# A change to a kernel

A Trainium2 kernel in Tile for eight cores. Each change is traced through the code before it is run; then its result is given, and at the end why.

## The inputs

From the reference program:

~~~python
kernel_name = 'mk_recurrent_d1_jaxref_r4_bee71b'
~~~

The reference program's inputs, by name, type and shape, before any split over the cores:

~~~text
L0_attn_x: bfloat16 [8, 512, 512]
L0_attn_W_in: bfloat16 [2048, 512]
L0_attn_conv_w: bfloat16 [1024, 1, 4]
L0_attn_conv_b: bfloat16 [1024]
L0_attn_W_x: bfloat16 [33, 1024]
L0_attn_A_log: bfloat16 [1024, 16]
L0_attn_dt_bias: bfloat16 [1024]
L0_attn_out_W: bfloat16 [512, 1024]
L0_attn_D: bfloat16 [1024]
L0_ffn_ln1_w: bfloat16 [512]
L0_ffn_ln2_w: bfloat16 [512]
L0_ffn_Wq: bfloat16 [512, 512]
L0_ffn_Wk: bfloat16 [512, 512]
L0_ffn_Wv: bfloat16 [512, 512]
L0_ffn_Wo: bfloat16 [512, 512]
L0_ffn_A: bfloat16 [512, 16]
L0_ffn_B: bfloat16 [16, 2048]
L0_ffn_W_in_base: bfloat16 [2048, 512]
L0_ffn_W_up_base: bfloat16 [2048, 512]
L0_ffn_W_down: bfloat16 [512, 2048]
~~~

## The kernel

This version passes the check below. Parts that the changes do not touch are left out, as marked.

~~~python
import contextlib
import concourse.bass as bass
import concourse.tile as tile
from concourse import mybir
F32 = mybir.dt.float32
BF = mybir.dt.bfloat16
OP = mybir.AluOpType
ACT = mybir.ActivationFunctionType
AX = mybir.AxisListType
GROUP = [list(range(8))]
def input_shard_spec():
    return {"L0_attn_x": (("core_a", "core_b", "hbm"), None, None)}
def kernel(tc, ins, outs):
    nc = tc.nc
    out = outs[0]
    x_in = ins["L0_attn_x"]
    PE, DVE, SC, GP, SP = nc.tensor, nc.vector, nc.scalar, nc.gpsimd, nc.sync
    TC = 64
    NCH = 512 // TC
    NSTEP = NCH * 4
    NEG = -1e30
    SAFE = 60.0
    with contextlib.ExitStack() as es:
        cp = es.enter_context(tc.sbuf_pool(name="cp", bufs=1))
        wp = es.enter_context(tc.sbuf_pool(name="wp", bufs=2))
        pmm = es.enter_context(tc.psum_pool(name="pmm", bufs=4))
        parg = es.enter_context(tc.psum_pool(name="parg", bufs=1))
        es.enter_context(tc.manual_schedule())
        pend = []
        live = [0]
        done = set()
        def pop1():
            n, fn, key, _ = pend.pop(0)
            fn()
            done.add(key)
            live[0] -= n
        def mm_tile(shape, dt=F32):
            while live[0] >= 4:
                if pend:
                    pop1()
                else:
                    late.pop(0)()
            live[0] += 1
            return pmm.tile(shape, dt, name="mm", tag="mm")
        def after(fn, key=None, n=1, act=False):
            pend.append((n, fn, key, act))
        def need(*keys):
            while any(k in keys for _, _, k, _ in pend):
                pop1()
        def flush():
            while pend:
                pop1()
        late = []
        HALF = "half"
        def after2(act_fn, dve_fn, key=None):
            def second():
                dve_fn()
                live[0] -= 1
                done.add(key)
            def first():
                if act_fn is not None:
                    act_fn()
                late.append(second)
            pend.append((0, first, None, True))
        def half_start():
            todo = late[:]
            late.clear()
            for fn in todo:
                fn()
            flush()
        def t1k(dt=BF, shape=(128, 512)):
            return wp.tile(list(shape), dt, name="t1k", tag="t1k", bufs=5)
        def t1p():
            return wp.tile([128, 512], BF, name="t1p", tag="t1p", bufs=3)
        x_sb = cp.tile([128, 4, 512], BF, name="x_sb")
        xv = x_in[0].rearrange("(tt p) d -> p tt d", p=128)
        SP.dma_start(out=x_sb[:, 0, :], in_=xv[:, 0, :])
        cw = cp.tile([128, 8, 4], BF, name="cw")
        SC.dma_start(out=cw[:], in_=ins["L0_attn_conv_w"][:, 0, :].rearrange("(j p) k -> p j k", p=128))
        winx = cp.tile([128, 4, 1024], BF, name="winx", tag="W0")
        winz = cp.tile([128, 4, 1024], BF, name="winz", tag="W1")
# ... lines 82 to 84 left out
        wx_n = cp.tile([33, 1024], BF, name="wx_n", tag="qk")
        SC.dma_start(out=wx_n[:], in_=ins["L0_attn_W_x"][:, :])
        al = wp.tile([128, 8, 16], BF, name="al", bufs=1)
        SC.dma_start(out=al[:], in_=ins["L0_attn_A_log"][:, :].rearrange("(j g) s -> g j s", g=128))
        cbm = cp.tile([128, 1024], BF, name="cbm", tag="w2")
        DVE.memset(cbm[:], 0.0)
        SC.dma_start(out=cbm[0:1, :], in_=ins["L0_attn_conv_b"][:].unsqueeze(0))
        dtb = wp.tile([128, 8], BF, name="dtb", bufs=1)
        SC.dma_start(out=dtb[:], in_=ins["L0_attn_dt_bias"][:].rearrange("(p j) -> p j", p=128))
        dcol = cp.tile([128, 8], BF, name="dcol")
        SP.dma_start(out=x_sb[:, 1:4, :], in_=xv[:, 1:4, :])
        SP.dma_start(out=dcol[:], in_=ins["L0_attn_D"][:].rearrange("(j p) -> p j", p=128))
        ln1 = cp.tile([128, 4], BF, name="ln1")
        ln2 = cp.tile([128, 4], BF, name="ln2")
        SP.dma_start(out=ln1[:], in_=ins["L0_ffn_ln1_w"][:].rearrange("(k p) -> p k", p=128))
        SP.dma_start(out=ln2[:], in_=ins["L0_ffn_ln2_w"][:].rearrange("(k p) -> p k", p=128))
        lnf = cp.tile([128, 2, 4], F32, name="lnf")
        setup = cp.tile([128, 3, 128], F32, name="setup")
        identf = setup[:, 0, :]
        ident = cp.tile([128, 128], BF, name="ident")
        GP.memset(identf, 1.0)
        GP.affine_select(out=identf, in_=identf, compare_op=OP.is_equal, fill=0.0, base=0,
                         pattern=[[-1, 128]], channel_multiplier=1)
        GP.tensor_copy(ident[:], identf)
        negm = cp.tile([128, 128], BF, name="negm")
# ... lines 110 to 112 left out
        negt = cp.tile([128, 128], BF, name="negt")
# ... lines 114 to 117 left out
        ones = cp.tile([128, 128], BF, name="ones")
# ... lines 119 to 121 left out
        xs = cp.tile([128, 8, 515], BF, name="xs", tag="B1")
        DVE.memset(xs[:, :, 0:3], 0.0)
        abuf = []
        for i in range(3):
            a = cp.tile([128, 32, TC], F32, name=f"abuf{i}")
            DVE.memset(a[:, :, 0:1], 0.0)
            abuf.append(a)
        mlo = cp.tile([128, 1], F32, name="mlo")
        DVE.tensor_reduce(mlo[:], setup[:, 0, 1::32], AX.X, OP.add)
        maskj = cp.tile([128, 8], F32, name="maskj")
        maskh = cp.tile([128, 8], BF, name="maskh")
        DVE.tensor_reduce(maskj[:], identf.rearrange("p (s j) -> p j s", j=8), AX.X, OP.add)
        DVE.tensor_scalar(maskh[:], maskj[:], 0.5, None, OP.mult)
        cmz = cp.tile([128, 66 * 32], BF, name="cmz")
        mv = cp.tile([128, 4, 2], F32, name="mv")
        rs = cp.tile([128, 2, 4], F32, name="rs")
        mhalf = cp.tile([128, 2, 4], F32, name="mhalf")
        DVE.memset(mhalf[:], -0.5)
        xnT = cp.tile([128, 4, 512], BF, name="xnT", tag="xnT")
        h1T = cp.tile([128, 4, 512], BF, name="h1T")
        bm = h1T[:].rearrange("p k t -> p (k t)")
        h2T = cp.tile([128, 4, 512], BF, name="h2T")
        def ln_stats(lo, hi):
            for tt in range(lo, hi):
                st = wp.tile([128, 6], F32, name="st")
                DVE.bn_stats(st[:], x_sb[:, tt, :])
                DVE.bn_aggr(mv[:, tt, :], st[:])
            DVE.tensor_scalar(rs[:, 0, lo:hi], mv[:, lo:hi, 1], 1e-5, None, OP.add)
            DVE.tensor_scalar(rs[:, 1, lo:hi], mv[:, lo:hi, 1], 1.0 + 1e-6, 1e-11, OP.mult, OP.add)
            GP.tensor_tensor(rs[:, :, lo:hi], rs[:, :, lo:hi], mhalf[:, :, lo:hi], OP.pow)
        def xn_tile(tt, w):
            xn = t1k()
            DVE.tensor_scalar(xn[:], x_sb[:, tt, :], mv[:, tt, 0:1], rs[:, w, tt:tt + 1], OP.subtract, OP.mult)
            return xn
        def xnT_tile(tt, xn):
            pt = mm_tile([128, 4, 128], BF)
            for k in range(4):
                PE.transpose(pt[:, k, :], xn[:, k * 128:(k + 1) * 128], ident[:])
            after(lambda: DVE.tensor_copy(xnT[:, :, tt * 128:(tt + 1) * 128], pt[:]), "xnT")
        cdiag = cp.tile([128, 8, 4, 128], BF, name="cdiag", tag="B2")
        cwf = cp.tile([128, 8, 4], F32, name="cwf")
        def cdiag_dve(j):
            for k in range(4):
                DVE.tensor_scalar(cdiag[:, j, k, :], ident[:], cwf[:, j, k:k + 1], None, OP.mult)
# ... lines 166 to 181 left out
        e3 = wp.tile([128, 3, 128], BF, name="e3", bufs=1)
# ... lines 183 to 185 left out
        atr = cp.tile([128, 4, 8, 128], BF, name="atr")
        ad = nc.dram_tensor("a_rows", [3, 128, 128], BF)
# ... lines 188 to 191 left out
        ddiag = cp.tile([128, 8, 128], BF, name="ddiag")
        dcf = cp.tile([128, 8], F32, name="dcf")
# ... lines 194 to 198 left out
        wxT = cp.tile([128, 8, 33], BF, name="wxT")
        wrep = cp.tile([128, 2, 8, 128], BF, name="wrep", tag="na")
# ... lines 201 to 216 left out
        dts = wp.tile([128, 1], F32, name="dts", bufs=1)
# ... lines 218 to 221 left out
        dtm = cp.tile([128, 1], F32, name="dtm")
        acol = cp.tile([128, 128], F32, name="acol")
        def dt_consts():
            pm = mm_tile([128, 129])
            PE.matmul(pm[:, 0:1], onesm, dts[:], start=True, stop=True)
            PE.transpose(pm[:, 1:129], efm, identf)
            DVE.tensor_copy(dtm[:], pm[:, 0:1])
            DVE.tensor_scalar(acol[:], pm[:, 1:129], -1.0, None, OP.mult)
            live[0] -= 1
        ln_stats(1, 4)
        xns = [xn_tile(tt, 0) for tt in range(1, 4)]
        scratch = [nc.dram_tensor(f"xsc{c}", [8, 128, TC], BF) for c in range(NCH)]
        sz = cp.tile([128, 8, 512], BF, name="sz")
        st_ = [dict() for _ in range(4)]
        def inproj():
            need("xnT")
            for j in range(8):
                p = mm_tile([128, 384])
                for k in range(4):
                    PE.matmul(p[:], winx[:, k, j * 128:(j + 1) * 128], xnT[:, k, 128:512],
                              start=(k == 0), stop=(k == 3))
                after(lambda j=j, p=p: SC.copy(xs[:, j, 131:515], p[:]), f"xs{j // 4}", act=True)
                yield 0.8
        def zproj(lo, hi):
            need("xnT")
            for j in range(lo, hi):
                p = mm_tile([128, 512])
                for k in range(4):
                    PE.matmul(p[:], winz[:, k, j * 128:(j + 1) * 128], xnT[:, k, :],
                              start=(k == 0), stop=(k == 3))
                th = t1k()
                after2(lambda p=p, th=th: SC.activation(th[:], p[:], ACT.Tanh, scale=0.5),
                       lambda j=j, p=p, th=th: DVE.scalar_tensor_tensor(sz[:, j, :], th[:], 1.0, p[:], OP.add, OP.mult),
                       ("sz", j))
                yield 1.0
        def conv(P):
            xc = cp.tile([128, 8, 128], BF, name=f"xc{P}")
            st_[P]["xc"] = xc
            for jh in range(2):
# ... lines 261 to 270 left out
                def store(ccs):
                    for cc in ccs:
                        SP.dma_start(out=scratch[P * 2 + cc][:, :, :].rearrange("j g t -> g j t"),
                                     in_=xc[:, :, cc * TC:(cc + 1) * TC])
                if P == 0:
                    def c(jh=jh, pf=pf, xo=xo, store=store):
                        SC.activation(xo, pf, ACT.Silu, scale=2.0)
                        if jh == 1:
                            store((0,))
                    after(c)
                else:
                    th = t1k()
                    def d(jh=jh, pf=pf, xo=xo, th=th, store=store):
                        DVE.scalar_tensor_tensor(xo, th[:], 1.0, pf, OP.add, OP.mult)
                        if jh == 1:
                            store((0, 1))
                    after2(lambda pf=pf, th=th: SC.activation(th[:], pf, ACT.Tanh), d, ("xc", P, jh))
                yield 2.0
        def pqs(Ps):
            for P in Ps:
# ... lines 291 to 298 left out
                cb = cp.tile([128, 128], BF, name=f"cb{P}")
                bdt = cp.tile([128, 128], BF, name=f"bdt{P}")
                st_[P].update(cb=cb, bdt=bdt)
                def c2(P, pb, vm):
                    dt = wp.tile([128, 128], F32, name="dt")
                    DVE.tensor_tensor(dt[:], pb[:, 0, :], vm[:], OP.max)
                    dh = wp.tile([128, 128], BF, name="dh")
                    DVE.tensor_copy(dh[:], dt[:])
                    rr = cp.tile([128, 128], BF, name=f"rr{P}")
                    DVE.scalar_tensor_tensor(rr[:], dh[:], mlo[:], dt[:], OP.mult, OP.subtract)
                    DVE.tensor_tensor(st_[P]["bdt"][:], pb[:, 1, :], dt[:], OP.mult)
                    a0 = cp.tile([128, 2, 128], BF, name=f"a0{P}")
                    for cc in range(2):
                        SC.activation(a0[:, cc, :], acol[:], ACT.Exp, scale=dt[:, cc * TC:cc * TC + 1])
                    st_[P].update(rr=rr, a0=a0)
                    st_[P][f"done{P}"] = True
                def c(P=P, pq=pq, cb=cb, c2=c2):
                    vm = wp.tile([128, 128], F32, name="vm")
                    pb = t1k(F32, (128, 2, 128))
                    DVE.tensor_scalar(vm[:], pq[:, 0, :], dtm[:], 30.0, OP.add, OP.min)
                    if P == 0:
                        DVE.tensor_scalar(pb[:, 0, :], pq[:, 0, :], dtm[:], None, OP.add)
                    else:
                        SC.activation(pb[:, 0, :], pq[:, 0, :], ACT.Identity, bias=dtm[:])
                    if P != 3:
                        SC.preload_act_table_set("natural_log_exp_and_others")
                    SC.activation(vm[:], vm[:], ACT.Exp)
                    SC.activation(vm[:], vm[:], ACT.Ln, bias=1.0)
                    SC.copy(pb[:, 1, :], pq[:, 1, :])
                    SC.copy(cb[:], pq[:, 2, :])
                    late.append(lambda: c2(P, pb, vm))
                after(c, f"pq{P}")
                yield 1.6
        us, pas, hs = {}, {}, {}
        def uload(n):
            if n >= NSTEP:
                return
            c, pc = divmod(n, 4)
            if f"done{c // 2}" not in st_[c // 2]:
                run_until(c // 2)
            u = wp.tile([128, 32, TC], BF, name="u", bufs=4)
            SP.dma_start(out=u[:].rearrange("p g t -> p (g t)"),
                         in_=scratch[c][:, pc * 32:(pc + 1) * 32, :].rearrange("j g t -> j (g t)")
                         .unsqueeze(0).to_broadcast([16, 8, 32 * TC]))
            us[n] = u
        def umul(n, e, bs=(0, 1)):
# ... lines 345 to 350 left out
            for b in bs:
                ub = u[:, b * 16:b * 16 + 16, :]
                e.tensor_tensor(ub, ub, st_[P]["bdt"][:, cc * TC:(cc + 1) * TC].unsqueeze(1)
                                .to_broadcast([128, 16, TC]), OP.mult)
            if c > 0 and 1 in bs:
                tmp = wp.tile([128, 32], F32, name="tmp")
                GP.tensor_tensor(tmp[:], st_[P]["a0"][:, cc, gs], hs[c - 1][:, gs, TC - 1], OP.mult)
                GP.tensor_tensor(u[:, :, 0], u[:, :, 0], tmp[:], OP.add)
        def args(n):
            if n >= NSTEP:
                return
            c, pc = divmod(n, 4)
            P, cc = divmod(c, 2)
            pas[n] = [parg.tile([128, 8, TC], F32, name=f"arg{r}") for r in range(4)]
            for q in range(8):
                for r in range(4):
                    PE.matmul(pas[n][r][:, q, :], atr[32 * r:32 * r + 3, pc, q, :],
                              st_[P]["rr"][32 * r:32 * r + 3, cc * TC:(cc + 1) * TC], start=True, stop=True)
        def exps(n, b):
            if n >= NSTEP:
                return
            a = abuf[n % 3]
            for r in (2 * b, 2 * b + 1):
                SC.activation(a[:, r * 8:r * 8 + 8, 1:TC], pas[n][r][:, :, 1:TC], ACT.Exp)
        def scan(n, b):
            c, pc = divmod(n, 4)
            if c not in hs:
                hs[c] = wp.tile([128, 128, TC], BF, name="h")
            lo = pc * 32 + b * 16
            DVE.tensor_tensor_scan(hs[c][:, lo:lo + 16, :].rearrange("p g t -> p (g t)"),
                                   abuf[n % 3][:, b * 16:b * 16 + 16, :].rearrange("p g t -> p (g t)"),
                                   us[n][:, b * 16:b * 16 + 16, :].rearrange("p g t -> p (g t)"),
                                   0.0, OP.mult, OP.add)
        def cmz_write(c):
            P, cc = divmod(c, 2)
            (DVE if c == NCH - 1 else GP).tensor_tensor(cmz[:, 32:32 + 64 * 32].rearrange("p (t x) -> p t x", x=32)[:, :, 0:8],
                              st_[P]["cb"][:, cc * TC:(cc + 1) * TC].unsqueeze(2).to_broadcast([128, TC, 8]),
                              maskh[:].unsqueeze(1).to_broadcast([128, TC, 8]), OP.mult)
        def ycalc(c):
            P, cc = divmod(c, 2)
            S = st_[P]
            cz = cmz
            tsl = slice(cc * TC, (cc + 1) * TC)
            py = mm_tile([128, 4, 128])
            yT = wp.tile([128, 4, 128], BF, name="yT", bufs=1)
            h = hs[c]
            for s in range(4):
                for t4 in range(4):
                    for i in range(4):
                        t = s * 16 + i * 4 + t4
                        o = 32 + 32 * t - 8 * t4
                        PE.matmul(py[32 * i:32 * i + 32, s, :], cz[:, o:o + 32], h[:, :, t],
                                  start=(t4 == 0), stop=(t4 == 3), skip_group_check=True)
            after(lambda: SC.copy(yT[:], py[:]), f"yT{c}", act=True)
            yield 1.8
            yield HALF
            while ("sz", 7) not in done:
                yield HALF
            need(f"yT{c}")
            p2 = mm_tile([128, TC, 8])
            for s in range(4):
                PE.matmul(p2[:, s * 16:s * 16 + 16, :].rearrange("p t j -> p (t j)"), yT[:, s, :], ident[:],
                          start=True, stop=False, skip_group_check=True)
            for j in range(8):
                PE.matmul(p2[:, :, j], ddiag[:, j, :], S["xc"][:, j, tsl], start=False, stop=True,
                          skip_group_check=True)
            szc = sz[:, :, c * TC:(c + 1) * TC]
            after2(None, lambda: DVE.tensor_tensor(szc, p2[:].rearrange("p t j -> p j t"), szc, OP.mult), f"yg{c}")
            yield 0.7
        g2 = cp.tile([128, 4, 512], BF, name="g2", tag="xnT")
        W = {}
        def outproj(t0, n, tag):
            P, o = divmod(t0, 128)
            p = mm_tile([128, 512])
            for j in range(8):
                PE.matmul(p[0:n, :], sz[:, j, t0:t0 + n], W["owT"][:, j, :], start=(j == 0), stop=(j == 7))
            fin = t1k()
            fo = t1k()
            live[0] -= 1
            DVE.tensor_tensor(fin[0:n, :], p[0:n, :], g2[o:o + n, P, :], OP.mult)
            DVE.tensor_tensor(fo[0:n, :], fin[0:n, :], x_sb[o:o + n, P, :], OP.add)
            ev = cp.tile([128, 8, 512], BF, name="ev", tag=tag)
# ... lines 433 to 438 left out
        def out_ready():
            if not pieces:
                return False
            t0, n, _ = pieces[0]
            ks = [f"yg{c}" for c in range(t0 // TC, (t0 + n) // TC)] + [f"g2{t0 // 128}"]
            return all(k in done for k in ks)
        def load_z():
            for q in range(2):
                SP.dma_start_transpose(winz[:, :, q * 512:(q + 1) * 512], W_in[1024 + q * 512:1536 + q * 512, :])
        def load_qk(w):
            if w == 0:
                W["wqkT"] = cp.tile([128, 2, 4, 512], BF, name="wqkT", tag="C1")
            SP.dma_start_transpose(W["wqkT"][:, w, :, :], ins[("L0_ffn_Wq", "L0_ffn_Wk")[w]][:, :])
        def load_vo():
            W["wvo"] = cp.tile([128, 2, 4, 512], BF, name="wvo", tag="C2")
            SP.dma_start(out=W["wvo"][:, 0, :, :], in_=ins["L0_ffn_Wv"][:, :].rearrange("(k p) d -> p k d", p=128))
            SP.dma_start(out=W["wvo"][:, 1, :, :], in_=ins["L0_ffn_Wo"][:, :].rearrange("(k p) d -> p k d", p=128))
            W["am"] = cp.tile([128, 4, 16], BF, name="am")
            SP.dma_start(out=W["am"][:], in_=ins["L0_ffn_A"][:, :].rearrange("(k p) r -> p k r", p=128))
        def htrans():
            xh = xn_tile(0, 1)
            for tt in range(4):
                nxt = xn_tile(tt + 1, 1) if tt < 3 else None
                if tt % 2 == 0:
                    yield HALF
                pt = mm_tile([128, 4, 128], BF)
                for k in range(4):
                    PE.transpose(pt[:, k, :], xh[:, k * 128:(k + 1) * 128], ident[:])
                xh = nxt
                sl = slice(tt * 128, (tt + 1) * 128)
                after(lambda pt=pt, sl=sl: SC.copy(h2T[:, :, sl], pt[:]), "hTa", act=True)
                yield 1.0
            need("hTa")
            yield HALF
            for k in range(4):
                DVE.tensor_scalar(h1T[:, k, :], h2T[:, k, :], lnf[:, 0, k:k + 1], None, OP.mult)
                DVE.tensor_scalar(h2T[:, k, :], h2T[:, k, :], lnf[:, 1, k:k + 1], None, OP.mult)
            W["hT"] = True
        w2 = cp.tile([128, 4, 256], BF, name="w2", tag="w2")
        vw = cp.tile([128, 4, 16, 17], BF, name="vw", tag="na")
        woa = wp.tile([128, 4, 4, 16], BF, name="woa", bufs=1)
        qk = [None]
        def qkproj(w):
            if qk[0] is None:
                qk[0] = cp.tile([128, 2, 4, 512], BF, name="qk", tag="qk")
            for m in range(4):
                p = mm_tile([128, 512])
                for k in range(4):
                    PE.matmul(p[:], W["wqkT"][:, w, k, m * 128:(m + 1) * 128], h1T[:, k, :],
                              start=(k == 0), stop=(k == 3))
                after(lambda m=m, p=p: SC.copy(qk[0][:, w, m, :], p[:]), "qk", act=True)
                yield 1.0
        def woa_stage():
            wvo, am = W["wvo"], W["am"]
            pw = mm_tile([128, 4, 16])
            for e in range(4):
                for o in range(4):
                    PE.matmul(pw[:, e, :], wvo[:, 1, o, e * 128:(e + 1) * 128], am[:, o, :],
                              start=(o == 0), stop=(o == 3))
            GP.memset(woa[:], 0.0)
            GP.memset(vw[:, :, :, 16:17], 1.0)
            def c():
                for i in range(4):
                    SC.copy(woa[32 * i:32 * i + 32, :, i, :], pw[32 * i:32 * i + 32, :, :])
            after(c, "woa", act=True)
            yield 0.7
        def w2_stage():
            need("woa")
            for d in range(4):
                p = mm_tile([128, 4, 64])
                for e in range(4):
                    PE.matmul(p[:, e, :], W["wvo"][:, 0, e, d * 128:(d + 1) * 128],
                              woa[:, e, :, :].rearrange("p h r -> p (h r)"), start=True, stop=True)
                after(lambda d=d, p=p: SC.copy(w2[:, d, :], p[:].rearrange("p e m -> p (e m)")), "w2", act=True)
                yield 0.3
        def vw_stage():
            need("w2")
            for tt in range(4):
                p = mm_tile([128, 256])
                for k in range(4):
                    PE.matmul(p[:], h1T[:, k, tt * 128:(tt + 1) * 128], w2[:, k, :], start=(k == 0), stop=(k == 3))
                after(lambda tt=tt, p=p: SC.copy(vw[:, tt, :, 0:16], p[:].rearrange("p (h r) -> p h r", r=16)), "vw", act=True)
                yield 0.6
        scale = 1.0 / (32.0 ** 0.5)
        na_ = [None]
        def scores(ip, m, pts):
            need("qk")
            for kts in ((0,), (1,), (2, 3)):
                ps = [mm_tile([128, 512]) for _ in range(2)]
                o = 0
                for kt in kts:
                    n = 512 - 128 * kt
                    for i in range(2):
                        rows = slice(32 * (2 * ip + i), 32 * (2 * ip + i) + 32)
                        PE.matmul(ps[i][:, o:o + n], qk[0][rows, 1, m, kt * 128:(kt + 1) * 128],
                                  qk[0][rows, 0, m, kt * 128:512], start=True, stop=False, skip_group_check=True)
                    for i in range(2):
                        PE.matmul(ps[i][:, o:o + 128], ident[:], negm[:], start=False, stop=True,
                                  skip_group_check=True)
                    o += n
                def c(i, p, kts):
                    o = 0
                    for kt in kts:
                        n = 512 - 128 * kt
                        SC.activation(pts[:, i, kt, 0:n], p[:, o:o + n], ACT.Exp, scale=scale)
                        o += n
                    if i == 1 and kts[0] == 2:
                        late.append(lambda: W.update({("pt", ip, m): True}))
                for i in range(2):
                    after(lambda i=i, p=ps[i], kts=kts: c(i, p, kts), ("pt", ip, m), act=True)
                yield 1.0
        def pv(ip, m, pts):
            while ("pt", ip, m) not in W:
                yield HALF
            need("vw")
            p = mm_tile([128, 4, 2, 17])
            for qt in range(4):
                for i in range(2):
                    for kt in range(qt + 1):
                        o = (qt - kt) * 128
                        PE.matmul(p[:, qt, i, :], pts[:, i, kt, o:o + 128], vw[:, kt, m * 4 + 2 * ip + i, :],
                                  start=(kt == 0), stop=(kt == qt))
            def c():
                first = ip == 0 and m == 0
                rec = wp.tile([128, 4, 2], F32, name="rec")
                DVE.reciprocal(rec[:], p[:, :, :, 16])
                dst = acc if first else wp.tile([128, 4, 2, 16], F32, name="atmp", bufs=1)
                DVE.tensor_tensor(dst[:], p[:, :, :, 0:16], rec[:].unsqueeze(3).to_broadcast([128, 4, 2, 16]), OP.mult)
                if not first:
                    DVE.tensor_tensor(acc[:], acc[:], dst[:], OP.add)
            after2(None, c, ("pv", ip, m))
            yield 0.8
        NUP = 11
        def attn_scores():
            prev = []
            f = 0
            for g in range(8):
                ip, m = divmod(g, 4)
                pts = cp.tile([128, 2, 4, 512], BF, name="pts", tag="C2" if g % 2 else "C1")
                if len(prev) == 2:
                    yield from pv(*prev.pop(0))
                for k, cst in enumerate(scores(ip, m, pts)):
                    yield cst
                    if k != 1 and "hmfree" in W and f < NUP:
                        yield from up_f(f)
                        f += 1
                        if f == 10:
                            yield from call(load_w, 0, 0)
                prev.append((ip, m, pts))
            yield from pv(*prev.pop(0))
            yield from ups(f, f + 1)
            yield from pv(*prev.pop(0))
            W["nup"] = f + 1
        def ups(lo, hi):
            for f in range(lo, hi):
                yield from up_f(f)
                if f == 9:
                    yield from call(load_w, 0, 0)
        blk = cp.tile([128, 4, 16], BF, name="blk")
        nmx = cp.tile([16, 2], F32, name="nmx")
        flag = cp.tile([1, 1], mybir.dt.int32, name="flag")
        bmax = cp.tile([1, 1], F32, name="bmax")
        def new_hm(hf):
            if hm[hf] is None:
                hm[hf] = cp.tile([128, 8, 512], BF, name="hm", tag=("B1", "B2")[hf])
        def bound_stream():
            while "vw" not in W or "hmfree" not in W:
                yield HALF
            new_hm(1)
            GP.memset(blk[:], 0.0)
            for m in range(4):
                for i in range(4):
                    GP.memset(blk[32 * i:32 * i + 32, m, 4 * m + i:4 * m + i + 1], 1.0)
            for w in range(2):
                for mh in range(2):
                    late.append(lambda w=w, mh=mh: SC.activation(hm[1][:, w * 4 + mh * 2:w * 4 + mh * 2 + 2, :],
                                                                 qk[0][:, w, mh * 2:mh * 2 + 2, :], ACT.Square))
                    yield HALF
            for w in range(2):
                pb = mm_tile([16, 512])
                for m in range(4):
                    PE.matmul(pb[:], blk[:, m, :], hm[1][:, w * 4 + m, :], start=(m == 0), stop=(m == 3))
                after2(None, lambda w=w, pb=pb: DVE.tensor_reduce(nmx[:, w:w + 1], pb[:], AX.X, OP.max))
                yield 0.9
                yield HALF
            late.append(lambda: late.append(lambda: DVE.tensor_tensor(nmx[:, 0:1], nmx[:, 0:1], nmx[:, 1:2], OP.mult)))
            yield from halves(3)
            pf = mm_tile([1, 16])
            PE.matmul(pf[:], nmx[:, 0:1], identf[0:16, 0:16], start=True, stop=True)
            def c():
                DVE.tensor_reduce(bmax[:], pf[:], AX.X, OP.max)
                DVE.tensor_scalar(flag[:], bmax[:], (SAFE / scale) ** 2, None, OP.is_le)
            after2(None, c)
            yield 0.1
            yield from halves(2)
            W["bound"] = True
        def true_max_attention():
            half_start()
            half_start()
            safe = nc.values_load(flag[0:1, 0:1], min_val=0, max_val=1)
            with tc.If(safe < 1):
                for m in range(4):
                    for i in range(4):
                        rows = slice(32 * i, 32 * i + 32)
                        for qt in range(4):
                            n = (qt + 1) * 128
                            p = pmm.tile([128, 512], F32, name="mm", tag="mm")
                            if qt:
                                PE.matmul(p[:, 0:n - 128], qk[0][rows, 0, m, n - 128:n], qk[0][rows, 1, m, 0:n - 128],
                                          start=True, stop=True, skip_group_check=True)
                            PE.matmul(p[:, n - 128:n], qk[0][rows, 0, m, n - 128:n], qk[0][rows, 1, m, n - 128:n],
                                      start=True, stop=False, skip_group_check=True)
                            PE.matmul(p[:, n - 128:n], ident[:], negt[:], start=False, stop=True,
                                      skip_group_check=True)
                            mx = wp.tile([128, 1], F32, name="mx", bufs=1)
                            DVE.tensor_reduce(mx[:], p[:, 0:n], AX.X, OP.max)
                            DVE.tensor_scalar(mx[:], mx[:], -scale, None, OP.mult)
                            pr = t1k()
                            SC.activation(pr[:, 0:n], p[:, 0:n], ACT.Exp, scale=scale, bias=mx[:])
                            pt = pmm.tile([128, 4, 128], BF, name="mm", tag="mm")
                            for kt in range(qt + 1):
                                PE.transpose(pt[:, kt, :], pr[:, kt * 128:(kt + 1) * 128], ident[:])
                            prT = t1k()
                            DVE.tensor_copy(prT[:, 0:n], pt[:, 0:qt + 1, :].rearrange("p k t -> p (k t)"))
                            po = pmm.tile([128, 17], F32, name="mm", tag="mm")
                            for kt in range(qt + 1):
                                PE.matmul(po[:], prT[:, kt * 128:(kt + 1) * 128], vw[:, kt, m * 4 + i, :],
                                          start=(kt == 0), stop=(kt == qt))
                            rec = wp.tile([128, 4, 2], F32, name="rec")
                            DVE.reciprocal(rec[:, 0, 0:1], po[:, 16:17])
                            if m == 0 and i == 0:
                                DVE.tensor_scalar(acc[:, qt, 0, :], po[:, 0:16], rec[:, 0, 0:1], None, OP.mult)
                                DVE.memset(acc[:, qt, 1, :], 0.0)
                            else:
                                DVE.scalar_tensor_tensor(acc[:, qt, 0, :], po[:, 0:16], rec[:, 0, 0:1],
                                                         acc[:, qt, 0, :], OP.mult, OP.add)
        acc = cp.tile([128, 4, 2, 16], F32, name="acc")
        at = cp.tile([128, 4, 16], F32, name="at")
        md = cp.tile([128, 4, 16], BF, name="md")
        hac = cp.tile([128, 4, 16], F32, name="hac")
        mdT = cp.tile([128, 512], BF, name="mdT")
        def attn_end():
            am = W["am"]
            ha = mm_tile([128, 4, 16])
            for tt in range(4):
                for k in range(4):
                    PE.matmul(ha[:, tt, :], h2T[:, k, tt * 128:(tt + 1) * 128], am[:, k, :],
                              start=(k == 0), stop=(k == 3))
            after(lambda: SC.copy(hac[:], ha[:]), "hac", act=True)
            GP.memset(mdT[:], 0.0)
            f = W["nup"]
            while ("pv", 1, 3) not in done:
                if f < 16:
                    yield from ups(f, f + 1)
                    f += 1
                else:
                    yield HALF
            while "bound" not in W:
                yield HALF
            true_max_attention()
            DVE.tensor_tensor(at[:], acc[:, :, 0, :], acc[:, :, 1, :], OP.add)
            SC.activation(at[:], at[:], ACT.Tanh)
            late.append(lambda: (DVE.scalar_tensor_tensor(md[:], at[:], 0.1, hac[:], OP.mult, OP.mult), done.add("md")))
            while "md" not in done:
                if f < 16:
                    yield from ups(f, f + 1)
                    f += 1
                else:
                    yield HALF
            pt = mm_tile([16, 512], BF)
            for tt in range(4):
                PE.transpose(pt[:, tt * 128:(tt + 1) * 128], md[:, tt, :], ident[:])
            after(lambda: SC.copy(mdT[0:16, :], pt[:]), "mdT", act=True)
            yield 0.4
            yield from ups(f, 16)
            W["updone"] = True
        hm = [None, None]
        def load_w(which, hf):
            w = cp.tile([128, 4, 1024], BF, name="wgu", tag=("W0", "W1")[hf])
            nm = ("L0_ffn_W_in_base", "L0_ffn_W_up_base")[which]
            for q in range(2):
                SP.dma_start_transpose(w[:, :, q * 512:(q + 1) * 512],
                                       ins[nm][hf * 1024 + q * 512:hf * 1024 + (q + 1) * 512, :])
            W[which, hf] = w
        def load_bm():
            SP.dma_start(out=bm[0:16, :], in_=ins["L0_ffn_B"][:, :])
        def load_wd(hf):
            w = cp.tile([128, 8, 512], BF, name="wd", tag=("C1", "C2")[hf])
            SP.dma_start_transpose(w[:], ins["L0_ffn_W_down"][:, hf * 1024:(hf + 1) * 1024])
            W["wd", hf] = w
        def load_ow():
            W["owT"] = cp.tile([128, 8, 512], BF, name="owT", tag="qk")
            SP.dma_start_transpose(W["owT"][:], ins["L0_attn_out_W"][:, :])
        def up_f(f):
            new_hm(f // 8)
            fs = slice((f % 8) * 128, (f % 8 + 1) * 128)
            pu = mm_tile([128, 512])
            for k in range(4):
                PE.matmul(pu[:], W[1, f // 8][:, k, fs], h2T[:, k, :], start=(k == 0), stop=(k == 3))
            after(lambda: SC.mul(hm[f // 8][:, f % 8, :], pu[:], 0.5), act=True)
            yield 0.8
        def gate_f(f):
            need("mdT")
            fs = slice((f % 8) * 128, (f % 8 + 1) * 128)
            pg = mm_tile([128, 512])
            for k in range(4):
                PE.matmul(pg[:], W[0, f // 8][:, k, fs], h2T[:, k, :], start=(k == 0), stop=False)
            PE.matmul(pg[:], bm[:, f * 128:(f + 1) * 128], mdT[:], start=False, stop=True)
            th = t1k()
            def c():
                gt = t1p()
                DVE.scalar_tensor_tensor(gt[:], th[:], 1.0, pg[:], OP.add, OP.mult)
                hf = hm[f // 8][:, f % 8, :]
                (GP if f % 2 else DVE).tensor_tensor(hf, hf, gt[:], OP.mult)
            after2(lambda: SC.activation(th[:], pg[:], ACT.Tanh, scale=0.5), c, ("hm", f))
            yield 1.2
        def downs(tts):
            while ("hm", 15) not in done:
                yield HALF
            ps = []
            for tt in tts:
                xn = xn_tile(tt, 0)
                p = mm_tile([128, 512])
                for f in range(16):
                    PE.matmul(p[:], hm[f // 8][:, f % 8, tt * 128:(tt + 1) * 128], W["wd", f // 8][:, f % 8, :],
                              start=(f == 0), stop=False)
                    if f == 7:
                        yield 2.0
                PE.matmul(p[:], ident[:], xn[:], start=False, stop=True)
                ps.append(p)
                yield 2.0
            def c():
                for tt, p in zip(tts, ps):
                    SC.activation(g2[:, tt, :], p[:], ACT.Silu)
                    done.add(f"g2{tt}")
            after(c, n=len(tts), act=True)
            yield 0.0
        def call(fn, *a):
            fn(*a)
            yield 0.0
        def mark(P):
            need(f"pq{P}")
            st_[P][f"done{P}"] = True
            yield 0.0
        def halves(k):
            for _ in range(k):
                yield HALF
        def main_stream():
            yield from inproj()
            yield from conv(1)
            yield HALF
            yield from pqs([1])
            W["pq1"] = True
            yield from conv(2)
            yield from conv(3)
            W["hmfree"] = True
            yield HALF
            yield from pqs([2, 3])
        def attn_stream():
            while "pq1" not in W:
                yield HALF
            yield from htrans()
            yield from woa_stage()
            yield from qkproj(0)
            yield from w2_stage()
            yield from qkproj(1)
            yield from vw_stage()
            W["vw"] = True
            yield from attn_scores()
            yield from call(load_bm)
            yield from attn_end()
            yield from call(load_wd, 0)
            yield from call(load_wd, 1)
            yield from call(load_ow)
            for f in range(16):
                while (0, f // 8) not in W:
                    yield HALF
                yield from gate_f(f)
            yield from downs((0, 1))
            yield from downs((2, 3))
        def fill_stream():
            while "pq1" not in W:
                yield HALF
            yield from zproj(0, 8)
            W["z"] = True
            yield from call(load_w, 1, 0)
            yield from halves(2)
            yield from call(load_w, 1, 1)
            while "updone" not in W:
                yield HALF
            yield from call(load_w, 0, 1)
        y_streams = []
        bgs = [bound_stream(), fill_stream(), main_stream(), attn_stream()]
        dead = set()
        debt = [0.0]
        def pull(b):
            debt[0] = min(debt[0] + b, b)
            blocked = set()
            while debt[0] > 0:
                src = next((g for g in y_streams + bgs if id(g) not in dead and id(g) not in blocked), None)
                if src is None:
                    return
                if live[0] >= 4:
# ... lines 842 to 847 left out
                except StopIteration:
                    dead.add(id(src))
                    keep.append(src)
                    continue
                if cst == HALF:
                    blocked.add(id(src))
                else:
                    debt[0] -= cst
        keep = []
        def run_until(P):
            for _ in range(40):
                if f"done{P}" in st_[P]:
                    return
                half_start()
                pull(5.0)
            raise RuntimeError("prep not reached")
        for _ in conv(0):
            pass
# ... lines 866 to 885 left out
        BUD = 2.5
        extra = {0: load_z, 1: lambda: load_qk(0), 2: lambda: load_qk(1), 3: load_vo}
        for n in range(NSTEP):
            scan(n, 0)
# ... lines 890 to 917 left out
~~~

## The check

Each version is built for the chip and then run in the instruction-level simulator with its race detector on. The run must end, and the outputs must be finite and agree with the reference within bounds. A version can fail by a data race, a semaphore race, a deadlock, NaN or inf, wrong values, a read of memory that it has not written, or a refusal by the build. The simulator fills memory that was never written with NaN and refuses most reads of bytes that still belong to an earlier tile. Tile gives a tile its slot at its first write; tiles of one tag take their slots in the order in which the code first writes them, while other ready work may be reordered; a deadlock over slots is found when the kernel is built.

## Change 1, to the kernel above

~~~diff
--- before.py
+++ after.py
@@ -18,8 +18,9 @@
     TC = 64
     NCH = 512 // TC
     NSTEP = NCH * 4
-    NEG = -1e30
+    NEG = -1e18
     SAFE = 60.0
+    DOWN = 2.0 ** -64
     with contextlib.ExitStack() as es:
         cp = es.enter_context(tc.sbuf_pool(name="cp", bufs=1))
         wp = es.enter_context(tc.sbuf_pool(name="wp", bufs=2))
@@ -383,6 +384,7 @@
                                    0.0, OP.mult, OP.add)
         def cmz_write(c):
             P, cc = divmod(c, 2)
+            assert c == 0 or ("y", c - 1) in W
             (DVE if c == NCH - 1 else GP).tensor_tensor(cmz[:, 32:32 + 64 * 32].rearrange("p (t x) -> p t x", x=32)[:, :, 0:8],
                               st_[P]["cb"][:, cc * TC:(cc + 1) * TC].unsqueeze(2).to_broadcast([128, TC, 8]),
                               maskh[:].unsqueeze(1).to_broadcast([128, TC, 8]), OP.mult)
@@ -392,7 +394,7 @@
             cz = cmz
             tsl = slice(cc * TC, (cc + 1) * TC)
             py = mm_tile([128, 4, 128])
-            yT = wp.tile([128, 4, 128], BF, name="yT", bufs=1)
+            yT = wp.tile([128, 4, 128], BF, name="yT", bufs=2)
             h = hs[c]
             for s in range(4):
                 for t4 in range(4):
@@ -401,6 +403,7 @@
                         o = 32 + 32 * t - 8 * t4
                         PE.matmul(py[32 * i:32 * i + 32, s, :], cz[:, o:o + 32], h[:, :, t],
                                   start=(t4 == 0), stop=(t4 == 3), skip_group_check=True)
+            W["y", c] = True
             after(lambda: SC.copy(yT[:], py[:]), f"yT{c}", act=True)
             yield 1.8
             yield HALF
@@ -410,7 +413,7 @@
             p2 = mm_tile([128, TC, 8])
             for s in range(4):
                 PE.matmul(p2[:, s * 16:s * 16 + 16, :].rearrange("p t j -> p (t j)"), yT[:, s, :], ident[:],
-                          start=True, stop=False, skip_group_check=True)
+                          start=(s == 0), stop=False, skip_group_check=True)
             for j in range(8):
                 PE.matmul(p2[:, :, j], ddiag[:, j, :], S["xc"][:, j, tsl], start=False, stop=True,
                           skip_group_check=True)
@@ -479,6 +482,9 @@
         woa = wp.tile([128, 4, 4, 16], BF, name="woa", bufs=1)
         qk = [None]
         def qkproj(w):
+            while "hmfree" not in W:
+                yield HALF
+            new_hm(1)
             if qk[0] is None:
                 qk[0] = cp.tile([128, 2, 4, 512], BF, name="qk", tag="qk")
             for m in range(4):
@@ -486,7 +492,10 @@
                 for k in range(4):
                     PE.matmul(p[:], W["wqkT"][:, w, k, m * 128:(m + 1) * 128], h1T[:, k, :],
                               start=(k == 0), stop=(k == 3))
-                after(lambda m=m, p=p: SC.copy(qk[0][:, w, m, :], p[:]), "qk", act=True)
+                def c(m=m, p=p):
+                    SC.copy(qk[0][:, w, m, :], p[:])
+                    SC.activation(hm[1][:, w * 4 + m, :], p[:], ACT.Square)
+                after(c, "qk", act=True)
                 yield 1.0
         def woa_stage():
             wvo, am = W["wvo"], W["am"]
@@ -531,7 +540,8 @@
                     for i in range(2):
                         rows = slice(32 * (2 * ip + i), 32 * (2 * ip + i) + 32)
                         PE.matmul(ps[i][:, o:o + n], qk[0][rows, 1, m, kt * 128:(kt + 1) * 128],
-                                  qk[0][rows, 0, m, kt * 128:512], start=True, stop=False, skip_group_check=True)
+                                  qk[0][rows, 0, m, kt * 128:512], start=(o == 0), stop=False,
+                                  skip_group_check=True)
                     for i in range(2):
                         PE.matmul(ps[i][:, o:o + 128], ident[:], negm[:], start=False, stop=True,
                                   skip_group_check=True)
@@ -597,41 +607,41 @@
         blk = cp.tile([128, 4, 16], BF, name="blk")
         nmx = cp.tile([16, 2], F32, name="nmx")
         flag = cp.tile([1, 1], mybir.dt.int32, name="flag")
-        bmax = cp.tile([1, 1], F32, name="bmax")
+        fcol = cp.tile([128, 1], F32, name="fcol")
         def new_hm(hf):
             if hm[hf] is None:
                 hm[hf] = cp.tile([128, 8, 512], BF, name="hm", tag=("B1", "B2")[hf])
         def bound_stream():
-            while "vw" not in W or "hmfree" not in W:
-                yield HALF
-            new_hm(1)
             GP.memset(blk[:], 0.0)
             for m in range(4):
                 for i in range(4):
                     GP.memset(blk[32 * i:32 * i + 32, m, 4 * m + i:4 * m + i + 1], 1.0)
-            for w in range(2):
-                for mh in range(2):
-                    late.append(lambda w=w, mh=mh: SC.activation(hm[1][:, w * 4 + mh * 2:w * 4 + mh * 2 + 2, :],
-                                                                 qk[0][:, w, mh * 2:mh * 2 + 2, :], ACT.Square))
-                    yield HALF
+            while "qk" not in W:
+                yield HALF
+            need("qk")
+            def reduce_w(w, pb):
+                DVE.tensor_reduce(nmx[:, w:w + 1], pb[:], AX.X, OP.max)
+                if w == 1:
+                    DVE.tensor_tensor(nmx[:, 0:1], nmx[:, 0:1], nmx[:, 1:2], OP.mult)
+                    DVE.tensor_scalar(nmx[:, 1:2], nmx[:, 0:1], (SAFE / scale) ** 2, None, OP.is_gt)
             for w in range(2):
                 pb = mm_tile([16, 512])
                 for m in range(4):
                     PE.matmul(pb[:], blk[:, m, :], hm[1][:, w * 4 + m, :], start=(m == 0), stop=(m == 3))
-                after2(None, lambda w=w, pb=pb: DVE.tensor_reduce(nmx[:, w:w + 1], pb[:], AX.X, OP.max))
+                after2(None, lambda w=w, pb=pb: reduce_w(w, pb), ("nmx", w))
                 yield 0.9
-                yield HALF
-            late.append(lambda: late.append(lambda: DVE.tensor_tensor(nmx[:, 0:1], nmx[:, 0:1], nmx[:, 1:2], OP.mult)))
-            yield from halves(3)
-            pf = mm_tile([1, 16])
-            PE.matmul(pf[:], nmx[:, 0:1], identf[0:16, 0:16], start=True, stop=True)
+            while ("nmx", 1) not in done:
+                yield HALF
+            yield HALF
+            pf = mm_tile([128, 1])
+            PE.matmul(pf[:], setup[0:16, 1, :], nmx[:, 1:2], start=True, stop=True)
             def c():
-                DVE.tensor_reduce(bmax[:], pf[:], AX.X, OP.max)
-                DVE.tensor_scalar(flag[:], bmax[:], (SAFE / scale) ** 2, None, OP.is_le)
+                DVE.tensor_scalar(fcol[:], pf[:], 0.0, DOWN, OP.is_le, OP.max)
+                DVE.tensor_scalar(flag[:], pf[0:1, :], 0.0, None, OP.is_le)
+                DVE.tensor_scalar(qk[0][:, 0, :, :], qk[0][:, 0, :, :], fcol[:], None, OP.mult)
+                W["bound"] = True
             after2(None, c)
             yield 0.1
-            yield from halves(2)
-            W["bound"] = True
         def true_max_attention():
             half_start()
             half_start()
@@ -647,14 +657,14 @@
                                 PE.matmul(p[:, 0:n - 128], qk[0][rows, 0, m, n - 128:n], qk[0][rows, 1, m, 0:n - 128],
                                           start=True, stop=True, skip_group_check=True)
                             PE.matmul(p[:, n - 128:n], qk[0][rows, 0, m, n - 128:n], qk[0][rows, 1, m, n - 128:n],
-                                      start=True, stop=False, skip_group_check=True)
+                                      start=(qt == 0), stop=False, skip_group_check=True)
                             PE.matmul(p[:, n - 128:n], ident[:], negt[:], start=False, stop=True,
                                       skip_group_check=True)
                             mx = wp.tile([128, 1], F32, name="mx", bufs=1)
                             DVE.tensor_reduce(mx[:], p[:, 0:n], AX.X, OP.max)
-                            DVE.tensor_scalar(mx[:], mx[:], -scale, None, OP.mult)
+                            DVE.tensor_scalar(mx[:], mx[:], -scale / DOWN, None, OP.mult)
                             pr = t1k()
-                            SC.activation(pr[:, 0:n], p[:, 0:n], ACT.Exp, scale=scale, bias=mx[:])
+                            SC.activation(pr[:, 0:n], p[:, 0:n], ACT.Exp, scale=scale / DOWN, bias=mx[:])
                             pt = pmm.tile([128, 4, 128], BF, name="mm", tag="mm")
                             for kt in range(qt + 1):
                                 PE.transpose(pt[:, kt, :], pr[:, kt * 128:(kt + 1) * 128], ident[:])
@@ -693,8 +703,6 @@
                     f += 1
                 else:
                     yield HALF
-            while "bound" not in W:
-                yield HALF
             true_max_attention()
             DVE.tensor_tensor(at[:], acc[:, :, 0, :], acc[:, :, 1, :], OP.add)
             SC.activation(at[:], at[:], ACT.Tanh)
@@ -798,12 +806,14 @@
             while "pq1" not in W:
                 yield HALF
             yield from htrans()
+            yield from qkproj(0)
+            yield from qkproj(1)
+            W["qk"] = True
             yield from woa_stage()
-            yield from qkproj(0)
             yield from w2_stage()
-            yield from qkproj(1)
             yield from vw_stage()
-            W["vw"] = True
+            while "bound" not in W:
+                yield HALF
             yield from attn_scores()
             yield from call(load_bm)
             yield from attn_end()
@@ -819,10 +829,11 @@
         def fill_stream():
             while "pq1" not in W:
                 yield HALF
+            yield from call(load_w, 1, 0)
+            while "qk" not in W:
+                yield HALF
             yield from zproj(0, 8)
             W["z"] = True
-            yield from call(load_w, 1, 0)
-            yield from halves(2)
             yield from call(load_w, 1, 1)
             while "updone" not in W:
                 yield HALF
~~~

### Trace

1. Hunks in order.
 - Constants: `NEG` -1e30 to -1e18 and new `DOWN = 2.0 ** -64`. They touch `negm`/`negt` and the exp scales.
 - `cmz_write`: a Python assert on `("y", c - 1) in W`.
 - `ycalc`: `yT` bufs 1 to 2, and `W["y", c] = True` after the py matmuls.
 - `ycalc` p2: `start=(s == 0)` over one 2 KiB bank of tag mm.
 - `qkproj`: waits for `hmfree`, calls `new_hm(1)` (tag B2), and adds a Square of p into `hm[1]`.
 - `scores`: `start=(o == 0)`.
 - `bound_stream`: rewritten around `fcol`, `nmx`, `flag` and an in-place scaling of q.
 - `true_max_attention`: starts and scales changed.
 - `attn_end`: the wait for `bound` is removed.
 - `attn_stream`: reordered, and waits for `bound` before scores.
 - `fill_stream`: `load_w(1,0)` moves before `zproj`, which now waits for `"qk"`.

2. NEG. Does -1e18 still mask? In the normal path exp gets 0.1768 * -1e18 = -1.8e17, which gives 0. In the fallback, `scale / DOWN` = 0.1768 * 1.84e19 = 3.26e18, so the product is -3.3e36, inside fp32 range. The old -1e30 would have overflowed. This hunk is consistent.

3. cmz assert. `W = {}` is made before any step runs, and c = 0 short-circuits. For c >= 1 the py matmuls of ycalc(c-1) must already be traced. `y_streams + bgs` puts y streams first, so a pull starts ycalc as soon as it is listed. The call sites are in the left-out end of the step loop. A ycalc blocked on `("sz", 7)` sets only its own id in `blocked`, so it does not stop the next one from setting `W["y", c]`.

4. yT with two slots. Late `zproj` makes ycalc(0) park after `SC.copy(yT[:], py[:])` with its transposing matmuls untraced. Can ycalc(2) ask for yT(0)'s slot first? Assuming about 2.5 units per half step (the loop is left out):
 - main needs 6.4 + 4 + 1.6 = 12 units up to `pq1`.
 - conv 2 and 3 take 8, and pqs 3.2, so main ends near 23 units.
 - ycalc(0) takes 1.8 after chunk 0 (step 4), htrans 4, and the two qkproj 8, so `"qk"` is near 37 units plus some halves lost to HALF, around step 8.
 - fill precedes attn in `bgs`, so zproj's 8 units end near step 10 or 11.
 ycalc(2) cannot begin before chunk 2's scans end at step 12. The margin is one to two steps. One slot would have been unsafe, since ycalc(1) starts near step 8; two appear to hold. Not proven, because part of `pull` is unseen.

5. Space: yT grows by 4*128*2 = 1024 B, and `fcol` replaces `bmax`. Large cp items in bytes:
 - x_sb 4096, W0+W1 16384, qk 8192, w2 2048, setup 1536, four 128-wide BF 1024.
 - B1 8240, abuf 24576, cmz 4224, xnT/h1T/h2T 12288, B2 8192, atr 8192, ddiag 2048, wxT 528.
 - na 4096, acol 512, sz 8192, xc 8192, cb/bdt/rr/a0 5120, C1+C2 16384, acc/at/md/hac/mdT 2176.
 These sum to 146240. In wp: t1k 5120, t1p 3072, u 16384, h 32768, vm/dt/dh 2560, yT 2048, woa 512, al 256, e3 768, atmp 512, together 64000. That is 210240, plus about 1500 for the many small tiles, so near 211.7 KB against about 212,800. About 1.1 KB remains with unseen tiles uncounted. The printed lines fit; a refusal stays possible.

6. p2 starts. p2 is 64*8 = 512 fp32, exactly one bank. The Trainium skill (PSUM page) states that a first matmul clears the bits of the whole bank on the written quadrants, and that a later one without it overwrites where the bit is clear. s = 0 clears all and writes columns 0-127. s = 1, 2, 3 find clear bits and overwrite. All 512 bits are then set, and the eight `ddiag` matmuls at stride 8 add. Correct. In the old text s = 3 would have cleared the bits of columns 0-383, so `ddiag` would have overwritten them there. That the old version passes means either a tolerant bound or a narrower clear in the simulator. With a narrower clear s = 1..3 could add to stale sums. The stated rule supports the new form; this residue stays a risk.

7. scores. For kts (2,3): kt = 2 writes columns 0-255 with start, then negm adds to 0-127. kt = 3 writes 256-383 with bits clear and overwrites, and negm adds there. For (0,) and (1,) o = 0. In the fallback, qt = 2 starts on columns 0-255, then writes 256-383 without start onto clear bits. qt = 0 has start itself. Both close.

8. qkproj. Is `hm[1]` on B2 free? `hmfree` is set only after conv(3) is exhausted, so every printed stream that could read `cdiag` has been traced and Tile orders the release. main does not depend on attn, so the wait ends. The closure binds m and p, and `w` is the parameter of its own generator. Square fills `w * 4 + m` = 0..7, all eight planes. `W["qk"]` is set after both calls, and bound does `need("qk")`, so the last pending closures run before the blk matmuls. Writer precedes reader.

9. Could `up_f(8..15)` overwrite the squares? Those calls come only in attn_scores and later, after `"bound"` in W, set in a closure traced after both blk reductions. Closed by `while "bound" not in W`.

10. bound arithmetic. `reduce_w(1)` multiplies the maxima and compares with `is_gt`, both [16,1] fp32 in SBUF. `pf` = `setup[0:16,1,:]`.T (16 by 128, fp32) times `nmx[:,1:2]` gives [128,1] in PSUM. Who writes `setup[:,1,:]`? Those lines are left out; the passing `onesm` or `efm` is probably there, and either would be positive, which suffices for a test against 0. If no head exceeds, pf = 0, so fcol = max(1, DOWN) = 1 and flag = 1. Otherwise fcol = 2^-64 and flag = 0. Each DVE op has one PSUM input at most. q is scaled in place over exactly equal patterns, with scores traced later. The max op is legal as second op.

11. Fallback: q times 2^-64 gives p times 2^-64; the max is multiplied by -scale/DOWN and exp uses scale/DOWN, recovering the originals. The earlier scores then are near 0, so exp gives about 1 with no inf, and acc is rebuilt at m = i = 0.

12. Removed wait in attn_end: `bound` is already required before attn_scores, so `flag` is written before `values_load`. Stream cycle test: bound needs qk; attn waits for bound after vw; fill needs qk; ycalc needs fill. No arrow returns to qkproj's predecessors. One soft path: `uload` may call `run_until`, which depends only on main.

13. fill. `load_w(1,0)` takes W0 from `winx`. Its last printed reader is inproj, complete before `pq1`. `load_w(1,1)` takes W1 from `winz` and still follows zproj. up_f(8) needs `W[1,1]`; fill outranks attn, so it is loaded well before. xnT is read later by zproj, while `g2` of the same tag is first written in downs. Downs come after gates, far later. Does late zproj strain `t1k` (5 slots)? It no longer overlaps htrans's two held tiles, and its own are bounded by four live mm tiles. Fine.

14. C1/C2: `pts` g = 0 replaces wqkT after both qkproj; g = 1 replaces wvo after w2_stage. Both hold under the new order, as woa and w2 precede vw.

15. Weighing. No certain fault appears. Possible ones: a space refusal from yT, the cmz assert or a yT slot cycle if the pull schedule runs late, then wrong values through the p2 bits or `setup[:,1,:]`. The riskiest new access is the second-slot reuse of yT with the delayed zproj, closed by fill's place ahead of attn in `bgs`. The forecast is a pass.

Verdict before the run: it passes the check (chance of passing: 71 in 100).

### Result

The version passed the check.

## Why change 1 passed

A near version deadlocked:

~~~text
concourse.bass_interp.DeadlockException: Deadlock detected!
Tile u_1841 (needed by I-1842, InstDMACopy from kernel.py::341) is waiting for a slot of tag 'u' (without tag= or offset=, a tile's tag is its name) of pool 'wp' (bufs=4); all of that tag's slots are held by u_1421, u_1507, u_1681, u_1763.
Tile yT_1604 (needed by I-1677, InstTensorCopy from kernel.py::405) is waiting for a slot of tag 'yT' (without tag= or offset=, a tile's tag is its name) of pool 'wp' (bufs=1); all of that tag's slots are held by yT_1098.
[cut]
~~~

From that version to this one:

~~~diff
--- before.py
+++ after.py
@@ -385,4 +385,5 @@
         def cmz_write(c):
             P, cc = divmod(c, 2)
+            assert c == 0 or ("y", c - 1) in W
             (DVE if c == NCH - 1 else GP).tensor_tensor(cmz[:, 32:32 + 64 * 32].rearrange("p (t x) -> p t x", x=32)[:, :, 0:8],
                               st_[P]["cb"][:, cc * TC:(cc + 1) * TC].unsqueeze(2).to_broadcast([128, TC, 8]),
@@ -394,5 +395,5 @@
             tsl = slice(cc * TC, (cc + 1) * TC)
             py = mm_tile([128, 4, 128])
-            yT = wp.tile([128, 4, 128], BF, name="yT", bufs=1)
+            yT = wp.tile([128, 4, 128], BF, name="yT", bufs=2)
             h = hs[c]
             for s in range(4):
@@ -403,4 +404,5 @@
                         PE.matmul(py[32 * i:32 * i + 32, s, :], cz[:, o:o + 32], h[:, :, t],
                                   start=(t4 == 0), stop=(t4 == 3), skip_group_check=True)
+            W["y", c] = True
             after(lambda: SC.copy(yT[:], py[:]), f"yT{c}", act=True)
             yield 1.8
~~~

The easiest place to break is the intermediate `yT` in `ycalc`. Each `ycalc` fills it with `SC.copy(yT[:], py[:])`. It then parks at `while ("sz", 7) not in done`, so the p2 matmuls that read `yT` are traced only after `zproj`. `fill_stream` now holds `zproj` back until `"qk"` is in `W`, so `ycalc(1)` can trace its copy while the reader of the first `yT` is untraced.

The near version had that same late `zproj` with `bufs=1`. Its message says `yT_1604`, needed by I-1677 (an InstTensorCopy), waits for the slot held by `yT_1098`. Likely these are chunks 1 and 0. Likely also the `zproj` Tanh that would lead to the release stands behind that copy on ScalarE, and the wait for a `u` slot is a consequence.

`yT = wp.tile([128, 4, 128], BF, name="yT", bufs=2)` lets the second copy proceed while the first tile is still held. The other two added lines, the assert and `W["y", c] = True`, only run while the kernel is traced and issue no instruction, so the second slot is what removes the fault. Two slots suffice as long as the p2 matmuls of chunk c do not depend on work queued behind the copy of chunk c+2; the passing run shows that no such deadlock is left.

The deciding rule comes from the message and the code: a tile takes its slot at its first write, and under `tc.manual_schedule()`, when all of the tag's slots are held, one of them must come free without work queued behind that write. In the original kernel `zproj` started at `"pq1"`, likely early enough to protect the single slot.

The trace in hindsight. The forecast was right. Step 4 decided it: it named the parked `yT`, said "One slot would have been unsafe", and placed `ycalc(1)` near step 8. The near run bears out that one slot is unsafe; its message gives no step number, so it does not confirm the estimate of step 8. Step 5's 146240 + 64000 = 210240 bytes recounts. Step 4 rested on a guessed budget of 2.5 units per half step, and steps 3, 4, 5, 6 and 10 touched left-out lines or open doubts. The pass settles the space doubt, the assert, the slot margin and, within the check's bounds, the p2 starts and `setup[:,1,:]`. It settles nothing about the chip.

To carry over. When a change delays the stream that a parked consumer waits for, count how many tiles of the parked tag can be written before the first one's reader is traced, and compare that count with `bufs`.
